# A change to a kernel

A Trainium2 kernel in Tile for eight cores. Each change is traced through the code before it is run; then its result is given, and at the end why.

## The kernel

This version passes the check below. Lines that stand in the diff are not repeated here, as marked.

~~~python
import ml_dtypes
import numpy as np
import concourse.bass as bass
from concourse import mybir
from concourse.libnrt import PhysicalAddress, logical_to_physical_core_id
from concourse.replica_groups import get_dma_mask_from_physical
BF = mybir.dt.bfloat16
FP = mybir.dt.float32
HF = mybir.dt.float16
ACTF = mybir.ActivationFunctionType
ALU = mybir.AluOpType
AX = mybir.AxisListType
ET = mybir.EngineType
def input_shard_spec():
    return {
        "x": (("core_a", "core_b", "hbm"), None, None),
        "cond_128": (("core_a", "core_b", "hbm"), None),
# ... lines 18 to 31 stand in the diff
    slopes = np.array([(2.0 ** (-0.25)) ** (i + 1) for i in range(32)], np.float32)
    q = np.arange(32)
    rel = (q[None, :] - q[:, None]).astype(np.float32)
    bias = slopes[None, :, None] * rel[:, None, :]
# ... lines 36 to 53 stand in the diff
    ):
        def sbt(name, shape, dt=BF):
            return sb.tile(shape, dt, name=name, tag=name)
        def ps(t, shape=(128, 512), dt=FP):
            return pp.tile(list(shape), dt, name=f"w{t}", tag=f"w{t}", bufs=2)
        def ps2(t):
            return pp.tile([128, 1024], FP, name=f"S{t}", tag=f"S{t}", bufs=1)
        def bc(ap, dim, n):
            a = ap.unsqueeze(dim)
# ... lines 63 to 182 stand in the diff
                    cs_ = slice(c * 128, (c + 1) * 128)
                    t_.matmul(pcT[:, cs_], lhsT=x[t][:, cs_], rhs=aggT[t][:].rearrange("p b o -> p (b o)"),
# ... lines 185 to 191 stand in the diff
                pkv = ps(t)
                for c in range(4):
                    t_.matmul(pkv[:, 0:128], lhsT=WkR[:, c, :], rhs=cT[:, c, :],
# ... lines 195 to 276 stand in the diff
                yT = sbt(f"yT{t}", [128, 4, 128])
                py = ps2(t)
                for c in range(4):
                    for tt in range(-1, 9):
                        for r in range(2):
                            rs = slice(64 * r, 64 * r + 64)
                            o = py[:, 512 * r + 66 * c:512 * r + 66 * c + 66]
                            if tt < 0:
                                t_.matmul(o, lhsT=ones[rs, :], rhs=dctx[t][rs, :], start=True, stop=False)
                            else:
                                t_.matmul(o, lhsT=xp[t][rs, c + tt:c + tt + 509:4], rhs=Wc[rs, tt, :],
                                          start=False, stop=(tt == 8))
                for r in range(2):
                    pv = py[:, 512 * r:512 * r + 264].rearrange("p (c n) -> p c n", c=4)
                    v.tensor_copy(ysr[t][:, :, 2 * r:2 * r + 2, 0], pv[:, :, 64:66])
                    s.copy(yT[:, :, 64 * r:64 * r + 64], pv[:, :, 0:64])
                st[t]["yT"] = yT
            def stage_router(t):
                pl = ps(t)
                for c in range(4):
                    t_.matmul(pl[:, 0:8], lhsT=ysr[t][:, c].rearrange("p b o -> p (b o)"), rhs=G[:, c, :],
                              start=(c == 0), stop=(c == 3))
                rm = sbt(f"rm{t}", [128, 1], FP)
                v.tensor_reduce(rm[:], pl[:, 0:8], AX.X, ALU.max, negate=True)
                re = sbt(f"re{t}", [128, 8], FP)
                rsum = sbt(f"rsum{t}", [128, 1], FP)
                s.activation(re[:], pl[:, 0:8], ACTF.Exp, bias=rm[:], accum_out=rsum[:])
                rr = sbt(f"rr{t}", [128, 1], FP)
                v.reciprocal(rr[:], rsum[:])
                co = sbt(f"co{t}", [128, 8, 64])
                v.tensor_scalar(co[:], bc(re[:], 2, 64), rr[:], None, ALU.mult)
                st[t]["co"] = co
            def stage_h(t):
                yT = st[t]["yT"]
                ph = ps(t)
                for n in range(4):
                    for c in range(4):
                        t_.matmul(ph[:, n * 128:(n + 1) * 128],
                                  lhsT=downc[:, c, n * 128:(n + 1) * 128], rhs=yT[:, c, :],
                                  start=(c == 0), stop=(c == 3))
                st[t]["ph"] = ph
            def stage_hs(t):
                ph, co = st[t]["ph"], st[t]["co"]
                pC = ps(t)
                for c in range(4):
                    t_.matmul(pC[:, 4 * c:4 * c + 4], lhsT=co[:, 2 * c:2 * c + 2, :].rearrange("p e r -> p (e r)"),
                              rhs=ident[:, 0:128:32], start=True, stop=True)
                Cc = sbt(f"Cc{t}", [128, 16], FP)
                v.tensor_copy(Cc[:], pC[:, 0:16])
                hs = sbt(f"hs{t}", [128, 4, 128])
                v.tensor_tensor(hs[:].rearrange("p c (b n) -> p (c b) n", b=4),
                                ph[:].rearrange("p (cb n) -> p cb n", n=32), bc(Cc[:], 2, 32), ALU.mult)
                st[t]["hs"] = hs
            def stage_base(t):
# ... lines 331 to 423 stand in the diff
            stage_base(0)
# ... lines 425 to 439 stand in the diff
~~~

## The check

Each version is built for the chip and then run in the instruction-level simulator with its race detector on. The run must end, and the outputs must be finite and agree with the reference within bounds. A version can fail by a data race, a semaphore race, a deadlock, NaN or inf, wrong values, a read of memory that it has not written, or a refusal by the build. The simulator fills memory that was never written with NaN and refuses most reads of bytes that still belong to an earlier tile. Tile gives a tile its slot at its first write; tiles of one tag take their slots in the order in which the code first writes them, while other ready work may be reordered; a deadlock over slots is found when the kernel is built.

## Change 1, to the kernel above

~~~diff
--- before.py
+++ after.py
@@ -18,14 +18,13 @@
     }
 def _const_tables():
     p = np.arange(128)
-    a = np.zeros((128, 338), np.float32)
+    a = np.zeros((128, 270), np.float32)
     a[:, 0:128] = np.eye(128)
-    a[:, 128:192] = (p[:, None] // 32) == (np.arange(64)[None, :] // 16)
-    a[:, 192:196] = (p[:, None] // 32) == np.arange(4)[None, :]
-    a[:, 196:204] = 0.25 * ((p[:, None] // 16) == np.arange(8)[None, :])
-    a[:, 204:208] = ((p[:, None] % 32) // 8) == np.arange(4)[None, :]
-    a[:, 208:210] = ((p[:, None] // 32) % 2) == np.arange(2)[None, :]
-    a[:, 210:338] = (p[:, None] % 32) == (p[None, :] % 32)
+    a[:, 128:132] = (p[:, None] // 32) == np.arange(4)[None, :]
+    a[:, 132:136] = 0.25 * (((p[:, None] // 16) % 4) == np.arange(4)[None, :])
+    a[:, 136:140] = ((p[:, None] % 32) // 8) == np.arange(4)[None, :]
+    a[:, 140:142] = ((p[:, None] // 32) % 2) == np.arange(2)[None, :]
+    a[:, 142:270] = (p[:, None] % 32) == (p[None, :] % 32)
     sel = np.zeros((8, 256), np.float32)
     for t in range(2):
         sel[:, 128 * t:128 + 128 * t] = np.arange(8)[:, None] == (4 * t + p[None, :] // 32)
@@ -36,18 +35,40 @@
     bias = np.where((q[None, :] <= q[:, None])[:, None, :], bias, -1e30)
     hi = bias.astype(ml_dtypes.bfloat16)
     lo = np.where(bias > -1e29, bias - hi.astype(np.float32), 0.0)
-    b = np.zeros((64, 1024), np.float32)
-    b[0:32, 0:1024] = hi.astype(np.float32).reshape(32, 1024)
-    b[32:64, 0:1024] = lo.reshape(32, 1024)
-    return tuple(z.astype(ml_dtypes.bfloat16) for z in (a, b, sel))
+    b = np.zeros((128, 512), np.float32)
+    for j in range(2):
+        hs = [8 * n + 4 * j + i for n in (0, 2, 1, 3) for i in range(4)]
+        b[64 * j:64 * j + 32] = hi.astype(np.float32)[:, hs].reshape(32, 512)
+        b[64 * j + 32:64 * j + 64] = lo[:, hs].reshape(32, 512)
+    def split3(z):
+        r = []
+        for _ in range(3):
+            w = z.astype(ml_dtypes.bfloat16).astype(np.float32)
+            r.append(w)
+            z = z - w
+        return np.stack(r)
+    c = np.zeros((70, 1152), np.float32)
+    for gq in range(8):
+        h = 8 * (0, 2, 1, 3)[gq % 4] + 4 * (gq // 4) + p // 32
+        k = p % 32
+        sl = slice(128 * gq, 128 * gq + 128)
+        c[0:16, sl] = np.arange(16)[:, None] == (4 * (gq % 4) + p // 32)[None, :]
+        c[32:64, sl] = q[:, None] == k[None, :]
+        c[64:67, sl] = split3((slopes[h] * k).astype(np.float32))
+        c[67:70, sl] = split3(-slopes[h])
+    c[32:64, 1024:] = np.where(q[:, None] > (p % 32)[None, :], -1e30, 0.0)
+    c[64:67, 1024:] = 1.0
+    c[67:70, 1024:] = (p % 32)[None, :]
+    return tuple(z.astype(ml_dtypes.bfloat16) for z in (a, b, sel, c))
 def kernel(tc, ins, outs):
     nc = tc.nc
     v, s, g, t_, y_ = nc.vector, nc.scalar, nc.gpsimd, nc.tensor, nc.sync
     out = outs[0]
-    ta, tb, ts = _const_tables()
+    ta, tb, ts, tl = _const_tables()
     ca_d = nc.inline_tensor(ta, name="const_a")
     cs_d = nc.inline_tensor(ts, name="const_s")
     cb_d = nc.inline_tensor(tb, name="const_b")
+    cl_d = nc.inline_tensor(tl, name="const_l")
     with (
         tc.tile_pool(name="sb", bufs=1) as sb,
         tc.tile_pool(name="psum", bufs=1, space=bass.MemoryType.PSUM) as pp,
@@ -63,120 +84,135 @@
             sh = list(a.shape)
             sh[dim] = n
             return a.broadcast_to(sh)
-        recv = [sbt(f"recv{t}", [128, 8, 512]) for t in range(2)]
-        osb = [sbt(f"osb{t}", [128, 512]) for t in range(2)]
-        condT_b, cond = sbt("condTb", [128, 8]), sbt("cond", [8, 128])
-        W0b, W1b = sbt("W0b", [128, 128]), sbt("W1b", [128, 128])
-        W0, W1, W2 = sbt("W0", [128, 128], FP), sbt("W1", [128, 128], FP), sbt("W2", [128, 8], FP)
-        b0, b1, b2 = sbt("b0", [128, 1], FP), sbt("b1", [128, 1], FP), sbt("b2", [128, 8], FP)
-        ca, cb, csel = sbt("ca", [128, 338]), sbt("cb", [64, 1024]), sbt("csel", [8, 256])
+        recv = [sbt("recv0", [128, 8, 512])] + [sbt(f"recv1{k}", [128, 8, 256]) for k in range(2)]
+        osb = [sbt("osb0", [128, 512])] + [sbt(f"osb1{k}", [128, 256]) for k in range(2)]
+        condT, cond = sbt("condT", [128, 8]), sbt("cond", [8, 128])
+        W0, W1b, W2b = sbt("W0", [128, 128]), sbt("W1b", [128, 128]), sbt("W2b", [128, 8])
+        W1, W2 = sbt("W1", [128, 128], FP), sbt("W2", [128, 8], FP)
+        b0, b1, b2 = sbt("b0", [1, 128]), sbt("b1", [1, 128]), sbt("b2", [1, 8])
+        ca, cb, csel = sbt("ca", [128, 270]), sbt("cb", [128, 512]), sbt("csel", [8, 256])
+        cl = sbt("cl", [70, 1152])
         p32 = sbt("p32", [32, 465])
         x = [sbt(f"x{t}", [128, 512]) for t in range(2)]
         Wq, Wkv, Wo = sbt("Wq", [128, 4, 512]), sbt("Wkv", [128, 4, 32]), sbt("Wo", [128, 4, 512])
         Worg, down, up = sbt("Worg", [128, 4, 512]), sbt("down", [128, 8, 4, 64]), sbt("up", [128, 4, 512])
         Wqf, keys = sbt("Wqf", [128, 512]), sbt("keys", [8, 128])
+        ones = sbt("ones", [128, 128])
+        xp = [sbt(f"xp{t}", [128, 520]) for t in range(2)]
+        ysr = [sbt(f"ysr{t}", [128, 4, 4, 32]) for t in range(2)]
         xr = ins["x"].rearrange("(t b) s h -> t (b s) h", t=2)
-        y_.dma_start(out=condT_b[:], in_=ins["cond_128"].rearrange("b d -> d b"))
-        y_.dma_start(out=W0b[:], in_=ins["L0_cond_W0"][:, :])
+        dum = sbt("dum", [128, 1], FP)
+        v.memset(dum[:], 0.0)
+        v.memset(ones[:], 1.0)
+        s.activation(dum[:], dum[:], ACTF.Gelu)
+        y_.dma_start(out=condT[:], in_=ins["cond_128"].rearrange("b d -> d b"))
+        y_.dma_start(out=W0[:], in_=ins["L0_cond_W0"][:, :])
+        y_.dma_start(out=b0[:], in_=ins["L0_cond_b0"][:].unsqueeze(0))
         y_.dma_start(out=W1b[:], in_=ins["L0_cond_W1"][:, :])
-        s.dma_start(out=p32[:, 0:256].rearrange("o (k i) -> o k i", k=8),
-                    in_=ins["L0_cond_weight"].rearrange("k o i one -> o k (i one)"))
-        s.dma_start(out=p32[:, 256:264], in_=ins["L0_cond_bias_k"].rearrange("k o -> o k"))
-        g.dma_start(out=b0[:], in_=ins["L0_cond_b0"][:].unsqueeze(1))
-        g.dma_start(out=W2[:], in_=ins["L0_cond_W2"][:, :])
-        g.dma_start(out=b1[:], in_=ins["L0_cond_b1"][:].unsqueeze(1))
-        g.dma_start(out=b2[:], in_=ins["L0_cond_b2"][:].partition_broadcast(128))
+        y_.dma_start(out=b1[:], in_=ins["L0_cond_b1"][:].unsqueeze(0))
+        g.dma_start(out=W2b[:], in_=ins["L0_cond_W2"][:, :])
+        g.dma_start(out=b2[:], in_=ins["L0_cond_b2"][:].unsqueeze(0))
+        g.dma_start(out=p32[:, 256:264], in_=ins["L0_cond_bias_k"].rearrange("k o -> o k"))
+        y_.dma_start(out=p32[:, 0:256].rearrange("o (k i) -> o k i", k=8),
+                     in_=ins["L0_cond_weight"].rearrange("k o i one -> o k (i one)"))
         y_.dma_start(out=ca[:], in_=ca_d[:, :])
         y_.dma_start(out=x[0][:], in_=xr[0])
         y_.dma_start(out=Wkv[:], in_=ins["L0_attn_Wkv"].rearrange("(c p) n -> p c n", p=128))
+        y_.dma_start(out=x[1][:], in_=xr[1])
+        y_.dma_start(out=cb[:], in_=cb_d[:, :])
         y_.dma_start(out=Wq[:], in_=ins["L0_attn_Wq"].rearrange("(c p) n -> p c n", p=128))
-        y_.dma_start(out=x[1][:], in_=xr[1])
         g.dma_start(out=p32[:, 264:336], in_=ins["L0_cond2_weight"].rearrange("o i t -> o (i t)"))
         g.dma_start(out=p32[:, 336:464], in_=ins["L0_cond2_c_weight"][:, :])
         g.dma_start(out=p32[:, 464:465], in_=ins["fside_S_0"][:].unsqueeze(1))
-        y_.dma_start(out=cb[:], in_=cb_d[:, :])
+        g.dma_start(out=cl[:], in_=cl_d[:, :])
+        y_.dma_start(out=Worg[:], in_=ins["L0_ffn_W_org"].rearrange("(c p) n -> p c n", p=128))
         g.dma_start(out=cond[:], in_=ins["cond_128"][:, :])
         g.dma_start(out=csel[:], in_=cs_d[:, :])
         g.dma_start(out=keys[:], in_=ins["L0_ffn_lora_keys"][:, :])
-        y_.dma_start(out=Wo[:], in_=ins["L0_attn_Wo"].rearrange("(c p) n -> p c n", p=128))
-        y_.dma_start(out=Worg[:], in_=ins["L0_ffn_W_org"].rearrange("(c p) n -> p c n", p=128))
+        wor = ins["L0_attn_Wo"].rearrange("(n m e) o -> n e m o", n=2, m=4)
+        for n in range(2):
+            y_.dma_start(out=Wo[64 * n:64 * n + 64], in_=wor[n])
+        y_.dma_start(out=Wqf[:], in_=ins["L0_ffn_Wq"][:, :])
         y_.dma_start(out=down[:].rearrange("p e c r -> p e (c r)"),
                      in_=ins["L0_ffn_lora_down"].rearrange("e (p c) r -> p e (c r)", c=4))
         y_.dma_start(out=up[:], in_=ins["L0_ffn_lora_up"].rearrange("(ch e) r o -> (e r) ch o", e=2))
-        y_.dma_start(out=Wqf[:], in_=ins["L0_ffn_Wq"][:, :])
         ident = ca[:, 0:128]
-        onesblk = ca[:, 128:192]
-        m4, m8, mg, m2 = ca[:, 192:196], ca[:, 196:204], ca[:, 204:208], ca[:, 208:210]
-        ind = ca[:, 210:338]
-        ones = sbt("ones", [128, 128])
-        g.memset(ones[:], 1.0)
-        xp = [sbt(f"xp{t}", [128, 520]) for t in range(2)]
-        ysr = [sbt(f"ysr{t}", [128, 4, 4, 32]) for t in range(2)]
-        for t in range(2):
-            g.memset(xp[t][:, 0:4], 0.0)
-            g.memset(xp[t][:, 516:520], 0.0)
-            g.memset(ysr[t][:], 0.0)
-        with tc.collective(replica_groups=[list(range(8))], shared_outs=[r[:] for r in recv], sems=2) as cc:
-            condT = sbt("condT", [128, 8], FP)
-            v.tensor_copy(condT[:], condT_b[:])
-            v.tensor_copy(W0[:], W0b[:])
+        m4, m8, mg, m2 = ca[:, 128:132], ca[:, 132:136], ca[:, 136:140], ca[:, 140:142]
+        ind = ca[:, 142:270]
+        with tc.collective(replica_groups=[list(range(8))], shared_outs=[r[:] for r in recv], sems=3) as cc:
+            p1 = ps(0)
+            t_.matmul(p1[:, 0:8], lhsT=W0[:], rhs=condT[:], start=True, stop=False)
+            t_.matmul(p1[:, 0:8], lhsT=b0[:], rhs=ones[0:1, 0:8], start=False, stop=True)
+            h1 = sbt("h1", [128, 8], FP)
+            s.activation(h1[:], p1[:, 0:8], ACTF.Gelu)
             v.tensor_copy(W1[:], W1b[:])
-            p1 = ps(0)
-            t_.matmul(p1[:, 0:8], lhsT=W0[:], rhs=condT[:], start=True, stop=True)
-            h1 = sbt("h1", [128, 8], FP)
-            s.activation(h1[:], p1[:, 0:8], ACTF.Gelu, bias=b0[:])
+            v.tensor_copy(W2[:], W2b[:])
             p2 = ps(1)
-            t_.matmul(p2[:, 0:8], lhsT=W1[:], rhs=h1[:], start=True, stop=True)
+            t_.matmul(p2[:, 0:8], lhsT=W1[:], rhs=h1[:], start=True, stop=False)
+            t_.matmul(p2[:, 0:8], lhsT=b1[:], rhs=ones[0:1, 0:8], start=False, stop=True)
             h2r = sbt("h2r", [128, 8, 32], FP)
-            s.activation(h2r[:], bc(p2[:, 0:8], 2, 32), ACTF.Gelu, bias=b1[:])
+            s.activation(h2r[:], bc(p2[:, 0:8], 2, 32), ACTF.Gelu)
+            s.activation(dum[:], dum[:], ACTF.Exp)
             p3 = ps(0)
             for t in range(2):
                 t_.matmul(p3[:, 8 * t:8 * t + 8],
                           lhsT=h2r[:, 4 * t:4 * t + 4, :].rearrange("p b o -> p (b o)"), rhs=W2[:],
-                          start=True, stop=True)
-            lg = sbt("lg", [128, 2, 8], FP)
-            v.tensor_tensor(lg[:], p3[:, 0:16].rearrange("p (t k) -> p t k", t=2), bc(b2[:], 1, 2), ALU.add)
-            lm = sbt("lm", [128, 2], FP)
-            v.tensor_reduce(lm[:], lg[:], AX.X, ALU.max)
-            v.tensor_tensor(lg[:], lg[:], bc(lm[:], 2, 8), ALU.subtract)
-            att = sbt("att", [128, 2, 8], FP)
-            s.activation(att[:], lg[:], ACTF.Exp)
-            ls = sbt("ls", [128, 2], FP)
-            v.tensor_reduce(ls[:], att[:], AX.X, ALU.add)
-            lr = sbt("lr", [128, 2], FP)
-            v.reciprocal(lr[:], ls[:])
-            v.tensor_tensor(att[:], att[:], bc(lr[:], 2, 8), ALU.mult)
+                          start=True, stop=False)
+                t_.matmul(p3[:, 8 * t:8 * t + 8], lhsT=ones[0:1, :], rhs=b2[:], start=False, stop=True)
             prep = ps(1)
             t_.matmul(prep[:, 0:264], lhsT=ind[0:32], rhs=p32[:, 0:264], start=True, stop=True)
+            lm = sbt("lm", [128, 2], FP)
+            v.tensor_reduce(lm[:], p3[:, 0:16].rearrange("p (t k) -> p t k", t=2), AX.X, ALU.max, negate=True)
+            att = sbt("att", [128, 2, 8], FP)
+            ls = sbt("ls", [128, 2], FP)
+            for t in range(2):
+                s.activation(att[:, t, :], p3[:, 8 * t:8 * t + 8], ACTF.Exp, bias=lm[:, t:t + 1],
+                             accum_out=ls[:, t:t + 1])
             prm = sbt("prm", [128, 264])
             v.tensor_copy(prm[:], prep[:, 0:264])
-            aggT, dagb = [], []
+            lr = sbt("lr", [128, 2], FP)
+            aggT, dagb, tmps = [], [], []
+            for t, e in ((0, v), (1, g)):
+                tmp = sbt(f"aggtmp{t}", [128, 8, 33], FP)
+                e.tensor_tensor(tmp[:, :, 0:32], prm[:, 0:256].rearrange("p (k i) -> p k i", k=8),
+                                bc(att[:, t, :], 2, 32), ALU.mult)
+                e.tensor_tensor(tmp[:, :, 32], prm[:, 256:264], att[:, t, :], ALU.mult)
+                tmps.append(tmp)
             for t in range(2):
-                tmp = sbt(f"aggtmp{t}", [128, 8, 33], FP)
-                v.tensor_tensor(tmp[:, :, 0:32], prm[:, 0:256].rearrange("p (k i) -> p k i", k=8),
-                                bc(att[:, t, :], 2, 32), ALU.mult)
-                v.tensor_tensor(tmp[:, :, 32], prm[:, 256:264], att[:, t, :], ALU.mult)
                 agg = sbt(f"agg{t}", [128, 33], FP)
-                v.tensor_reduce(agg[:], tmp[:].rearrange("p k i -> p i k"), AX.X, ALU.add)
+                v.tensor_reduce(agg[:], tmps[t][:].rearrange("p k i -> p i k"), AX.X, ALU.add)
+                if t == 0:
+                    v.reciprocal(lr[:], ls[:])
+                v.tensor_scalar(agg[:], agg[:], lr[:, t:t + 1], None, ALU.mult)
                 agt = sbt(f"agt{t}", [128, 32], FP)
                 v.transpose(agt[:], agg[:, 0:32])
                 ab = sbt(f"aggT{t}", [128, 4, 32], HF)
                 v.tensor_tensor(ab[:], bc(agt[:], 1, 4), bc(m4, 2, 32), ALU.mult)
                 aggT.append(ab)
                 db = sbt(f"dagb{t}", [128, 128], HF)
-                v.tensor_scalar(db[:], ident, agg[:, 32:33], None, ALU.mult)
+                s.activation(db[:], ident, ACTF.Copy, scale=agg[:, 32:33])
                 dagb.append(db)
             WkR = sbt("WkR", [128, 4, 128])
             for c in range(4):
                 g.tensor_copy(WkR[:, c, :].rearrange("p (h d) -> p h d", h=8), bc(Wkv[:, c, 0:16], 1, 8))
-            S = []
+            Rm = [[sbt(f"Rm{t}{j}", [70, 128]) for j in range(2)] for t in range(2)]
+            Vb = [sbt(f"Vb{t}", [128, 4, 68]) for t in range(2)]
             for t in range(2):
+                g.tensor_copy(Vb[t][:, :, 64:68], bc(m4, 1, 4))
+                for j in range(2):
+                    g.tensor_copy(Rm[t][j][:], cl[:, 1024:1152])
+            for t in range(2):
+                g.memset(xp[t][:, 0:4], 0.0)
+                g.memset(xp[t][:, 516:520], 0.0)
+                g.memset(ysr[t][:], 0.0)
+            S = [None, None]
+            st = [dict(), dict()]
+            def stage_sb(t):
                 sp = ps2(t)
                 for hf in range(2):
-                    t_.matmul(sp[:, hf * 512:(hf + 1) * 512], lhsT=ind[0:64],
-                              rhs=cb[:, hf * 512:(hf + 1) * 512], start=True, stop=False)
-                S.append(sp)
-            st = [dict(), dict()]
+                    t_.matmul(sp[:, hf * 512:(hf + 1) * 512], lhsT=ind[64 * hf:64 * hf + 64],
+                              rhs=cb[64 * hf:64 * hf + 64], start=True, stop=True, skip_group_check=True)
+                S[t] = sp
             def stage_a(t):
                 pcT = ps(t)
                 for c in range(4):
@@ -185,7 +221,8 @@
                               start=True, stop=False)
                     t_.matmul(pcT[:, cs_], lhsT=ones[:], rhs=dagb[t][:], start=False, stop=True)
                 cT = sbt(f"cT{t}", [128, 4, 128], HF)
-                s.copy(cT[:].rearrange("p c n -> p (c n)"), pcT[:])
+                s.copy(cT[:, 0:2].rearrange("p c n -> p (c n)"), pcT[:, 0:256])
+                v.tensor_copy(cT[:, 2:4].rearrange("p c n -> p (c n)"), pcT[:, 256:512])
                 st[t]["cT"] = cT
             def stage_kv(t):
                 cT = st[t]["cT"]
@@ -195,82 +232,95 @@
                               start=(c == 0), stop=(c == 3))
                 for c in range(4):
                     t_.matmul(pkv[:, 128:144], lhsT=cT[:, c, :], rhs=Wkv[:, c, 16:32], start=(c == 0), stop=(c == 3))
-                kR = sbt(f"kR{t}", [128, 128], HF)
-                v.tensor_copy(kR[:], pkv[:, 0:128])
+                Kb = sbt(f"Kb{t}", [128, 4, 4, 32], HF)
+                v.tensor_tensor(Kb[:], bc(pkv[:, 0:128].rearrange("p (b k) -> p b k", b=4), 2, 4),
+                                bc(bc(m8, 1, 4), 3, 32), ALU.mult)
                 Ve = sbt(f"Ve{t}", [128, 4, 16], HF)
                 v.tensor_tensor(Ve[:], bc(pkv[:, 128:144], 1, 4), bc(m4, 2, 16), ALU.mult)
-                Kb = sbt(f"Kb{t}", [128, 8, 128], HF)
-                g.tensor_tensor(Kb[:], bc(kR[:], 1, 8), bc(m8, 2, 128), ALU.mult)
                 st[t].update(Ve=Ve, Kb=Kb)
             def stage_q(t):
                 cT = st[t]["cT"]
                 pq = ps(t)
-                for n in range(4):
+                for i, n in enumerate((0, 2, 1, 3)):
                     for c in range(4):
-                        t_.matmul(pq[:, n * 128:(n + 1) * 128], lhsT=Wq[:, c, n * 128:(n + 1) * 128],
+                        t_.matmul(pq[:, i * 128:(i + 1) * 128], lhsT=Wq[:, c, n * 128:(n + 1) * 128],
                                   rhs=cT[:, c, :], start=(c == 0), stop=(c == 3))
                 qT = sbt(f"qT{t}", [128, 4, 128], HF)
                 s.copy(qT[:].rearrange("p c n -> p (c n)"), pq[:])
+                st[t].update(qT=qT)
+            def stage_v(t):
                 pv = ps(t)
                 t_.matmul(pv[:, 0:64], lhsT=ind, rhs=st[t]["Ve"][:].rearrange("p b d -> p (b d)"), start=True, stop=True)
-                Vb = sbt(f"Vb{t}", [128, 4, 4, 16])
-                v.tensor_tensor(Vb[:], bc(pv[:, 0:64].rearrange("p (b d) -> p b d", b=4), 2, 4),
+                v.tensor_tensor(Vb[t][:, :, 0:64].rearrange("p b (h d) -> p b h d", h=4),
+                                bc(pv[:, 0:64].rearrange("p (b d) -> p b d", b=4), 2, 4),
                                 bc(bc(m4, 1, 4), 3, 16), ALU.mult)
-                st[t].update(qT=qT, Vb=Vb)
             def stage_s(t):
                 qT, Kb = st[t]["qT"], st[t]["Kb"]
                 for n in range(4):
+                    for hf in range(2):
+                        for b in range(4):
+                            o = hf * 512 + n * 128
+                            t_.matmul(S[t][32 * b:32 * b + 32, o:o + 128],
+                                      lhsT=qT[64 * hf:64 * hf + 64, n, 32 * b:32 * b + 32],
+                                      rhs=Kb[64 * hf:64 * hf + 64, b].rearrange("p h k -> p (h k)"),
+                                      start=False, stop=True, skip_group_check=True)
+            def stage_stq(t):
+                qT, Kb = st[t]["qT"], st[t]["Kb"]
+                ST = [ps(t), ps(t)]
+                for b in range(4):
+                    for j in range(2):
+                        t_.matmul(ST[j][:].rearrange("p (n q) -> p n q", n=4)[:, :, 32 * b:32 * b + 32],
+                                  lhsT=Kb[64 * j:64 * j + 64, b].rearrange("p h k -> p (h k)"),
+                                  rhs=qT[64 * j:64 * j + 64, :, 32 * b:32 * b + 32],
+                                  start=(b == 0), stop=True, skip_group_check=True)
+                st[t]["ST"] = ST
+                st[t]["AT"] = [sbt(f"AT{t}{j}", [128, 4, 128]) for j in range(2)]
+            def stage_max(t, j):
+                mx = sbt(f"mx{t}{j}", [128, 16])
+                s3 = S[t][:].rearrange("p (h k) -> p h k", h=32)
+                with nc.allow_low_precision("row max rounded to bf16"):
+                    v.tensor_reduce(mx[:], s3[:, 16 * j:16 * j + 16], AX.X, ALU.max, negate=True)
+                st[t][f"mx{j}"] = mx
+            def stage_mt(t, j):
+                mx = st[t][f"mx{j}"]
+                pm = S[t][:, 512 * j:512 * j + 64].bitcast(BF)
+                t_.transpose(pm[0:16, 0:128], mx[:], ident)
+                s.copy(Rm[t][j][0:16, :], pm[0:16, 0:128])
+            def stage_exp(t, j):
+                ST, AT = st[t]["ST"][j], st[t]["AT"][j]
+                for k in range(4):
+                    gq = 4 * j + k
+                    t_.matmul(ST[:, 128 * k:128 * k + 128], lhsT=cl[:, 128 * gq:128 * gq + 128], rhs=Rm[t][j][:],
+                              start=False, stop=True, skip_group_check=True)
+                s.activation(AT[:].rearrange("p g n -> p (g n)"), ST[:], ACTF.Exp)
+            def stage_av(t, j):
+                AT = st[t]["AT"][j]
+                if j == 0:
+                    st[t]["pO"] = ps2(t)
+                    st[t]["oT"] = sbt(f"oT{t}", [128, 4, 128])
+                pO = st[t]["pO"]
+                for k in range(4):
                     for b in range(4):
-                        t_.matmul(S[t][32 * b:32 * b + 32, n * 256:(n + 1) * 256],
-                                  lhsT=qT[:, n, 32 * b:32 * b + 32], rhs=Kb[:, :, 32 * b:32 * b + 32],
-                                  start=False, stop=(n % 2 == 1))
-                mx = sbt(f"mx{t}", [128, 32])
-                s3 = S[t][:].rearrange("p (h k) -> p h k", h=32)
-                for hf in range(2):
-                    with nc.allow_low_precision("row max rounded to bf16"):
-                        v.tensor_reduce(mx[:, 16 * hf:16 * hf + 16], s3[:, 16 * hf:16 * hf + 16], AX.X, ALU.max, negate=True)
-                st[t]["mx"] = mx
-            def stage_exp(t):
-                mx = st[t]["mx"]
-                A = sbt(f"A{t}", [128, 1024])
-                for hf in range(2):
-                    t_.matmul(S[t][:, 512 * hf:512 * hf + 512], lhsT=ident, rhs=bc(mx[:, 16 * hf:16 * hf + 16], 2, 32),
-                              start=False, stop=True, skip_group_check=True)
-                    s.activation(A[:, 512 * hf:512 * hf + 512], S[t][:, 512 * hf:512 * hf + 512], ACTF.Exp)
-                st[t]["A"] = A
-            def stage_tr(t):
-                A = st[t]["A"]
-                pa = ps(t, (128, 1024), BF)
-                AT = sbt(f"AT{t}", [128, 8, 128])
-                for hf in range(2):
-                    for gq in range(4 * hf, 4 * hf + 4):
-                        t_.transpose(pa[:, gq * 128:(gq + 1) * 128], A[:, gq * 128:(gq + 1) * 128], ident)
-                    v.tensor_copy(AT[:, 4 * hf:4 * hf + 4].rearrange("p g n -> p (g n)"), pa[:, 512 * hf:512 * hf + 512])
-                st[t]["AT"] = AT
-            def stage_av(t):
-                AT, Vb = st[t]["AT"], st[t]["Vb"]
-                pd = ps2(t)
-                pD, pO = pd[:, 0:512], pd[:, 512:1024]
-                for gq in range(8):
-                    hf, ch = gq % 2, gq // 2
-                    t_.matmul(pD[64 * hf:64 * hf + 64, ch * 128:(ch + 1) * 128], lhsT=onesblk, rhs=AT[:, gq, :],
-                              start=True, stop=True, skip_group_check=True)
-                for b in range(4):
-                    for gq in range(8):
-                        hf, ch = gq % 2, gq // 2
-                        t_.matmul(pO[64 * hf:64 * hf + 64, ch * 128 + 32 * b:ch * 128 + 32 * b + 32],
-                                  lhsT=Vb[:, b].rearrange("p h d -> p (h d)"), rhs=AT[:, gq, 32 * b:32 * b + 32],
+                        t_.matmul(pO[32 * b:32 * b + 32, 512 * j + 68 * k:512 * j + 68 * k + 68],
+                                  lhsT=AT[:, k, 32 * b:32 * b + 32], rhs=Vb[t][:, b, :],
                                   start=True, stop=True, skip_group_check=True)
-                rD = sbt(f"rD{t}", [128, 512], FP)
-                s.activation(rD[:], pD, ACTF.Ln)
-                s.activation(rD[:], rD[:], ACTF.Exp, scale=-1.0)
-                oT = sbt(f"oT{t}", [128, 4, 128])
-                v.tensor_tensor(oT[:].rearrange("p c n -> p (c n)"), pO, rD[:], ALU.mult)
-                st[t]["oT"] = oT
+                po = pO[:, 512 * j:512 * j + 272].rearrange("p (g n) -> p g n", g=4)
+                rD = sbt(f"rD{t}{j}", [128, 4, 4], FP)
+                v.reciprocal(rD[:], po[:, :, 64:68])
+                on = sbt(f"on{t}{j}", [128, 256])
+                v.tensor_tensor(on[:].rearrange("p (g h d) -> p g h d", g=4, h=4),
+                                po[:, :, 0:64].rearrange("p g (h d) -> p g h d", h=4), bc(rD[:], 3, 16), ALU.mult)
+                st[t][f"on{j}"] = on
+            def stage_ot(t, j):
+                on, oT = st[t][f"on{j}"], st[t]["oT"]
+                pt = ps(t, (128, 1024), BF)
+                for k in range(2):
+                    t_.transpose(pt[:, 128 * k:128 * k + 128], on[:, 128 * k:128 * k + 128], ident)
+                s.copy(oT[:, j::2], pt[:, 0:256].rearrange("p (c n) -> p c n", c=2))
             def stage_o(t):
                 oT = st[t]["oT"]
                 px = ps(t)
-                for c in range(4):
+                for c in (0, 2, 1, 3):
                     t_.matmul(px[:], lhsT=oT[:, c, :], rhs=Wo[:, c, :], start=(c == 0), stop=(c == 3))
                 v.tensor_tensor(xp[t][:, 4:516], px[:], x[t][:], ALU.add)
             def stage_conv(t):
@@ -331,93 +381,129 @@
                 yT = st[t]["yT"]
                 po = ps2(t)
                 for c in range(4):
-                    t_.matmul(po[:, 0:512], lhsT=yT[:, c, :], rhs=WoT[:, c, :], start=(c == 0), stop=False)
+                    t_.matmul(po[:, 0:512], lhsT=yT[:, c, :], rhs=WoT[:, c, :], start=(c == 0), stop=(c == 3))
                 st[t]["po"] = po
             def stage_out(t):
                 po, hs = st[t]["po"], st[t]["hs"]
-                for c in range(4):
-                    t_.matmul(po[:, 0:512], lhsT=hs[:, c, :], rhs=up[:, c, :], start=False, stop=(c == 3))
-                v.tensor_tensor(osb[t][:], po[:, 0:512], xp[t][:, 4:516], ALU.add)
+                pieces = [(0, 0, 512)] if t == 0 else [(1, 0, 256), (2, 256, 512)]
+                for k, lo_, hi_ in pieces:
+                    for c in range(4):
+                        t_.matmul(po[:, lo_:hi_], lhsT=hs[:, c, :], rhs=up[:, c, lo_:hi_], start=False, stop=(c == 3),
+                                  skip_group_check=True)
+                    v.tensor_tensor(osb[k][:], po[:, lo_:hi_], xp[t][:, 4 + lo_:4 + hi_], ALU.add)
+            def send(pieces, first):
                 for arm in tc.SwitchCoreId([ET.Pool], n=128):
                     r = arm.logical % 8
                     root = logical_to_physical_core_id(arm.logical - r, arm.pa.node_id)
                     rpa = PhysicalAddress.from_phys(root)
-                    if r != 0:
-                        cc.remote_dma(recv[t][:, r], osb[t][:], pid=rpa.pnc, routing_id=rpa.rid,
-                                      dma_engine_mask=get_dma_mask_from_physical(arm.pa.phys, root),
-                                      remote_sem=cc.sems[t])
-                    else:
-                        if t == 0:
-                            cc.wait_entry_barrier(synchronizes=[])
-                        tot = sum(
-                            bin(get_dma_mask_from_physical(
-                                logical_to_physical_core_id(arm.logical + k, arm.pa.node_id), arm.pa.phys)).count("1")
-                            for k in range(1, 8))
-                        cc.wait_inc(cc.sems[t], tot, acquire=[recv[t][:]])
-            stage_a(0)
-            stage_a(1)
-            stage_kv(0)
-            stage_q(0)
-            stage_s(0)
-            stage_kv(1)
-            stage_q(1)
-            stage_exp(0)
-            stage_s(1)
-            stage_tr(0)
-            stage_exp(1)
-            prep2 = ps(1)
-            t_.matmul(prep2[:, 0:201], lhsT=ind[0:32], rhs=p32[:, 264:465], start=True, stop=True)
-            prm2 = sbt("prm2", [128, 201])
-            s.copy(prm2[:], prep2[:, 0:201])
-            E = sbt("convE", [128, 9, 4, 8])
-            wv = prm2[:, 0:72].rearrange("p (i t) -> p t i", i=8)
-            v.tensor_tensor(E[:], bc(wv, 2, 4), bc(bc(mg, 1, 9), 3, 8), ALU.mult)
-            ETr = sbt("convET", [128, 9, 32])
-            v.transpose(ETr[:].rearrange("p t o -> p (t o)"), E[:].rearrange("p t a b -> p (t a b)"))
-            Wc = sbt("Wc", [128, 9, 66])
-            v.tensor_tensor(Wc[:, :, 0:64].rearrange("p t (b o) -> p t b o", b=2), bc(ETr[:], 2, 2),
-                            bc(bc(m2, 1, 9), 3, 32), ALU.mult)
-            wsum = sbt("wsum", [128, 9], FP)
-            v.tensor_reduce(wsum[:], ETr[:], AX.X, ALU.add)
-            v.tensor_tensor(Wc[:, :, 64:66], bc(wsum[:], 2, 2), bc(m2, 1, 9), ALU.mult)
-            dctx = []
-            for t in range(2):
+                    for k in pieces:
+                        if r != 0:
+                            cc.remote_dma(recv[k][:, r], osb[k][:], pid=rpa.pnc, routing_id=rpa.rid,
+                                          dma_engine_mask=get_dma_mask_from_physical(arm.pa.phys, root),
+                                          remote_sem=cc.sems[k])
+                        else:
+                            if first and k == pieces[0]:
+                                cc.wait_entry_barrier(synchronizes=[])
+                            tot = sum(
+                                bin(get_dma_mask_from_physical(
+                                    logical_to_physical_core_id(arm.logical + q, arm.pa.node_id), arm.pa.phys)).count("1")
+                                for q in range(1, 8))
+                            cc.wait_inc(cc.sems[k], tot, acquire=[recv[k][:]])
+            def prep_conv():
+                prep2 = ps(1)
+                t_.matmul(prep2[:, 0:201], lhsT=ind[0:32], rhs=p32[:, 264:465], start=True, stop=True)
+                prm2 = sbt("prm2", [128, 201])
+                s.copy(prm2[:], prep2[:, 0:201])
+                E = sbt("convE", [128, 9, 4, 8])
+                wv = prm2[:, 0:72].rearrange("p (i t) -> p t i", i=8)
+                g.tensor_tensor(E[:], bc(wv, 2, 4), bc(bc(mg, 1, 9), 3, 8), ALU.mult)
+                ETr = sbt("convET", [128, 9, 32])
+                v.transpose(ETr[:].rearrange("p t o -> p (t o)"), E[:].rearrange("p t a b -> p (t a b)"))
+                Wc = sbt("Wc", [128, 9, 66])
+                g.tensor_tensor(Wc[:, :, 0:64].rearrange("p t (b o) -> p t b o", b=2), bc(ETr[:], 2, 2),
+                                bc(bc(m2, 1, 9), 3, 32), ALU.mult)
+                wsum = sbt("wsum", [128, 9], FP)
+                v.tensor_reduce(wsum[:], ETr[:], AX.X, ALU.add)
+                g.tensor_tensor(Wc[:, :, 64:66], bc(wsum[:], 2, 2), bc(m2, 1, 9), ALU.mult)
+                return prm2, Wc
+            def prep_ctx(t):
                 pr = ps(t)
                 t_.matmul(pr[:, 0:128], lhsT=csel[:, 128 * t:128 * t + 128], rhs=cond[:], start=True, stop=True)
                 cj = sbt(f"cj{t}", [128, 128], FP)
                 v.tensor_tensor(cj[:], pr[:, 0:128], prm2[:, 72:200], ALU.mult)
                 cs = sbt(f"cs{t}", [128, 1], FP)
                 v.tensor_reduce(cs[:], cj[:], AX.X, ALU.add)
-                v.tensor_tensor(cs[:], cs[:], prm2[:, 200:201], ALU.add)
+                g.tensor_tensor(cs[:], cs[:], prm2[:, 200:201], ALU.add)
                 dc = sbt(f"dctx{t}", [128, 66])
                 for r in range(2):
                     rs = slice(64 * r, 64 * r + 64)
-                    v.tensor_scalar(dc[rs, 0:64], ident[rs, rs], cs[rs], None, ALU.mult)
-                v.tensor_scalar(dc[:, 64:66], m2, cs[:], None, ALU.mult)
-                dctx.append(dc)
-            pk = ps(1)
-            t_.matmul(pk[:, 0:8], lhsT=keys[:], rhs=ident[0:8, 0:8], start=True, stop=True)
-            kT = sbt("kT", [128, 8])
-            v.tensor_copy(kT[:], pk[:, 0:8])
-            pg = ps(1)
-            for c in range(4):
-                t_.matmul(pg[:, 8 * c:8 * c + 8], lhsT=Wqf[:, c::4], rhs=kT[:], start=True, stop=True)
-            G = sbt("G", [128, 4, 8])
-            v.tensor_scalar(G[:].rearrange("p c e -> p (c e)"), pg[:, 0:32], float(1.0 / (32.0 * np.sqrt(128.0))), None, ALU.mult)
+                    g.tensor_scalar(dc[rs, 0:64], ident[rs, rs], cs[rs], None, ALU.mult)
+                g.tensor_scalar(dc[:, 64:66], m2, cs[:], None, ALU.mult)
+                return dc
+            def prep_router():
+                pk = ps(1)
+                t_.matmul(pk[:, 0:8], lhsT=keys[:], rhs=ident[0:8, 0:8], start=True, stop=True)
+                kT = sbt("kT", [128, 8])
+                s.copy(kT[:], pk[:, 0:8])
+                pg = ps(1)
+                for c in range(4):
+                    t_.matmul(pg[:, 8 * c:8 * c + 8], lhsT=Wqf[:, c::4], rhs=kT[:], start=True, stop=True)
+                G = sbt("G", [128, 4, 8])
+                s.activation(G[:].rearrange("p c e -> p (c e)"), pg[:, 0:32], ACTF.Copy,
+                             scale=float(1.0 / (32.0 * np.sqrt(128.0))))
+                return G
+            WoT = sbt("WoT", [128, 4, 512])
+            def prep_wot(c, t, eng):
+                pw = ps(t, (128, 1024), BF)
+                for oc in range(4):
+                    t_.transpose(pw[:, oc * 128:(oc + 1) * 128], Worg[:, oc, c::4], ident)
+                eng(WoT[:, c, :], pw[:, 0:512])
+            stage_a(0)
+            stage_sb(0)
+            stage_a(1)
+            stage_kv(0)
+            stage_sb(1)
+            stage_q(0)
+            stage_kv(1)
+            stage_v(0)
+            stage_s(0)
+            stage_stq(0)
+            stage_q(1)
+            stage_max(0, 0)
+            stage_v(1)
+            stage_max(0, 1)
+            stage_mt(0, 0)
+            stage_s(1)
+            stage_exp(0, 0)
+            stage_mt(0, 1)
+            stage_stq(1)
+            stage_max(1, 0)
+            stage_exp(0, 1)
+            stage_max(1, 1)
+            stage_av(0, 0)
+            stage_mt(1, 0)
+            stage_av(0, 1)
+            stage_exp(1, 0)
+            stage_mt(1, 1)
+            stage_ot(0, 0)
+            stage_exp(1, 1)
+            stage_ot(0, 1)
+            prm2, Wc = prep_conv()
+            dctx = [prep_ctx(t) for t in range(2)]
+            stage_av(1, 0)
+            stage_o(0)
+            prep_wot(0, 0, v.tensor_copy)
+            stage_av(1, 1)
+            G = prep_router()
             downc = sbt("downc", [128, 4, 512])
             for c in range(4):
                 g.tensor_copy(downc[:, c, :].rearrange("p (e r) -> p e r", e=8), down[:, :, c, :])
-            WoT = sbt("WoT", [128, 4, 512])
-            for c in range(4):
-                pw = ps(c % 2, (128, 1024), BF)
-                for oc in range(4):
-                    t_.transpose(pw[:, oc * 128:(oc + 1) * 128], Worg[:, oc, c::4], ident)
-                s.copy(WoT[:, c, :], pw[:, 0:512])
-            stage_av(0)
-            stage_tr(1)
-            stage_o(0)
-            stage_av(1)
+            stage_ot(1, 0)
+            prep_wot(1, 0, s.copy)
+            stage_ot(1, 1)
             stage_conv(0)
+            prep_wot(2, 0, s.copy)
+            prep_wot(3, 0, s.copy)
             stage_o(1)
             stage_router(0)
             stage_h(0)
@@ -425,15 +511,16 @@
             stage_conv(1)
             stage_hs(0)
             stage_out(0)
+            send([0], True)
             stage_router(1)
             stage_h(1)
             stage_base(1)
             stage_hs(1)
             stage_out(1)
+            send([1, 2], False)
         o4 = out.rearrange("(r t b) s h -> t (b s) r h", r=8, t=2)
-        for t in range(2):
-            for arm in tc.SwitchCoreId([ET.SP], n=128):
-                if arm.logical % 8 == 0:
-                    y_.dma_start(out=o4[t][:, 0], in_=osb[t][:])
-                    y_.dma_start(out=o4[t][:, 1:4], in_=recv[t][:, 1:4])
-                    y_.dma_start(out=o4[t][:, 4:8], in_=recv[t][:, 4:8])
+        for arm in tc.SwitchCoreId([ET.SP], n=128):
+            if arm.logical % 8 == 0:
+                for k, t, lo_, hi_ in ((0, 0, 0, 512), (1, 1, 0, 256), (2, 1, 256, 512)):
+                    y_.dma_start(out=o4[t][:, 0, lo_:hi_], in_=osb[k][:])
+                    y_.dma_start(out=o4[t][:, 1:8, lo_:hi_], in_=recv[k][:, 1:8])
~~~

### Trace

1. Hunks in order.
 - Tables: `a` shrinks to 270 columns, `b` becomes [128, 512], and a new `c` [70, 1152] is added.
 - Tiles: `recv` and `osb` become three pieces. `b0`, `b1` and `b2` become bf16 rows. `cl`, `Rm` and `dum` are new.
 - DMA queues are reordered, and `Wo` loads in two halves.
 - Conditioning: biases enter by K=1 matmuls, and normalization moves after the reduce.
 - Attention: `S` is kept for the maxima only. Transposed scores go to two `w{t}` banks, and AV produces numerator and denominator together.
 - `stage_out` splits for t=1, `send` is separate with `sems=3`, prep becomes functions, and the stages and output stores are reordered.

2. Table columns. 128:132 is `m4`, 132:136 `m8`, 136:140 `mg`, 140:142 `m2`, and 142:270 `ind`. The slices in the kernel match, and 142+128=270 fills `a`. In `b`, `hi[:, hs]` is [32,16,32], reshaped to [32,512]. In `c`, `split3` of a 128-vector gives [3,128], which fits rows 64:67 and 67:70. Rows 16:32 stay zero in both column parts.

3. Are the new bf16 bias loads legal on `y_`? A cast would need GpSimd. Printed loads with no cast already put `L0_cond_W0` and `L0_cond_W1` into bf16 tiles from `y_`, while the old FP bias tiles went through `g`, which can cast. That fits bf16 inputs, but the dtype of `L0_cond_b0` is not printed, so a small risk remains.

4. Conditioning matmuls. `p1` gets K=128 with start, then `b0` [1,128] by `ones[0:1, 0:8]` with start=False. Its bits are set, so it adds. `p2` is the same, an fp32 product followed by a bf16 one. In `p3`, t=0 opens and closes columns 0:8, then t=1 starts on columns 8:16. That start clears bits, not data, and columns 0:8 get no more additions. `ones` comes from `v.memset(ones[:], 1.0)` ahead of use. `lm` is negated, so `bias=lm` gives exp(x−max). `ls` is filled for both t before `v.reciprocal(lr[:], ls[:])`. Since `agg` is linear in `att`, scaling all 33 columns by `lr` equals the old order.

5. GpSimd operands. `e.tensor_tensor` with e=g reads `prm` and `att`, and `prep_conv` and `prep_ctx` read `prm2`, `mg`, `m2`, `ETr`, `wsum`, `ident` and `cs`. All are SBUF tiles, so the no-PSUM rule holds. `s.activation(db[:], ident, ACTF.Copy, scale=agg[:, 32:33])` uses a per-partition scale, which the Trainium skill's ScalarE page allows generally. It states no exclusion for Copy, so a builder check there cannot be wholly excluded.

6. `S`. `stage_sb` hf=0 uses rows 0:64 into bank 0, and hf=1 uses rows 64:128 into bank 1, each setting bits on all 512 columns. Could `stage_s` put two row tiles in one bank? `o = hf * 512 + n * 128`: hf=0, n=0 covers columns 0:128; hf=1, n=3 covers 896:1024. Row tile hf writes bank hf only. The PSUM page's row-tile collision is therefore kept apart, and start=False adds to the bias.

7. Head order. Position i of `qT` is chunk n of (0,2,1,3), and partition half j holds heads 8n+4j..+3. `Kb[p,b,h,k]` masks by (p//16)%4==h and scales by 0.25. `S` column 512j+128i+32h+k is thus head 8n+4j+h, exactly `hs`. The `c` formula for gq=4j+i yields the same head. For gq=5: 8·2+4=20 upward; `hs` for j=1, i=1 also gives 20.

8. `ST`. b=0 starts, clearing the bank and writing columns 128n..+31. b=1, 2 and 3 find clear bits and overwrite their own columns. ST[j] takes row tile j alone at this stage. `stage_exp` then adds K=70 products over all 128 columns of each group. Row selection gives −max. Rows 32:64 give −1e30 when k>q, and rows 64:70 give slope·k − slope·q, equal to `rel`. Does K=70 into ST[1] overlap an earlier 64-row tile still running? Its rhs waits on `Rm`, which comes from the `t_.transpose` in `stage_mt`. K=70 does not fit in a 64-row tile, so it is not in the tiling mode of the `stage_stq` matmuls. For t=1, `stage_mt(1, 0)` also follows `stage_stq(1)`. No same-mode tile pair remains.

9. `Rm`: `g.tensor_copy` writes all 70 rows from `cl`, then `s.copy` replaces rows 0:16. `pm` views 64 fp32 columns as 128 bf16. Input `mx`, output and identity are bf16, so the transpose writes a legal dtype with even runs. It overwrites bank j only after `tensor_reduce` read it, by a tracked dependence. Nothing later adds to those S columns.

10. PSUM slots. Tag w0 runs p1, p3, pcT, pkv, pq, pv, ST0, ST1, and next the `stage_ot(0, 0)` tile. Both ST tiles end in exp(0,0) and exp(0,1), which precede it and need no w0 tile. In w1, `prep2` is the first request after ST0 and ST1, written after exp(1,1). Tag S0 runs sp, pO, py, po: `stage_av(0, 0)` follows `stage_mt(0, 1)`. S1 likewise follows `stage_mt(1, 1)`. Late in w0 come pl, ph, pC: pl ends before pC while ph is held, so two slots suffice. No cycle forms.

11. AV. k=0, b=0 writes partitions 0:32, columns 0:68; k=3, b=3, j=1 writes partitions 96:128, columns 716:784. Later starts in the same quadrant clear bits only. Columns 64:68 are the row sums through `m4`, positive because the diagonal is unmasked. Each DVE operation takes one PSUM tensor. `on` column 64g+16h+d transposes into c=j+2k, with half hh holding chunk n=k+2hh. `Wo` half hh, m=c has row 256hh+64(j+2k)+e = 128n+64j+e, the same feature. Both c halves are written before `stage_o`.

12. `stage_out`, t=1. Piece 2 writes columns 256:512 of the bank whose columns 0:256 DVE is reading. The same-bank pair of engines is serialized by the framework's bank tracking, which covers a collision. Base bits are set, so start=False adds. The split `cT` reads by ScalarE and VectorE share a bank and rest on that same ordering.

13. `send`. Pieces 1 and 2 use `cc.sems[1]` and `cc.sems[2]`, and `sems=3` covers index 2. Each root wait sums seven masks, one transfer per sender per piece. The generator's `q` leaves piece `k` alone. The final stores read `recv[k][:, 1:8]`, all acquired. Slot 0 is never read.

14. Closure names: `prm2`, `Wc`, `dctx`, `G`, `downc` and `WoT` are bound before the stages that call them.

15. Weighing. The riskiest new access is the K=70 accumulation onto `ST`. It is closed by `start=(b == 0)` leaving every bit set, and by matching head orders. The remaining doubts are the input dtype and Copy with a tile scale, both build refusals without printed support. No fault was found, and the forecast is a pass.

Verdict before the run: it passes the check (chance of passing: 82 in 100).

### Result

The version passed the check.

## Why change 1 passed

A near version produced NaN or inf:

~~~text
concourse.bass_interp.WorkerFailure: Worker process crashed during simulation: 1 (exit code 1), 2 (exit code 1), 3 (exit code 1), 4 (exit code 1), 5 (exit code 1), 6 (exit code 1), 7 (exit code 1), 8 (exit code 1)
Worker 1 raised bass_rust.NonfiniteError: dt.float32@w0_359_set:[[512, 128], [1, 512]]_acted has 1 nonfinite elements, 0.00152587890625%
(The other workers' errors are in this exception's `raised`, and on stderr.)
~~~

From that version to this one:

~~~diff
--- before.py
+++ after.py
@@ -273,5 +273,5 @@
                                   lhsT=Kb[64 * j:64 * j + 64, b].rearrange("p h k -> p (h k)"),
                                   rhs=qT[64 * j:64 * j + 64, :, 32 * b:32 * b + 32],
-                                  start=True, stop=True, skip_group_check=True)
+                                  start=(b == 0), stop=True, skip_group_check=True)
                 st[t]["ST"] = ST
                 st[t]["AT"] = [sbt(f"AT{t}{j}", [128, 4, 128]) for j in range(2)]
@@ -382,5 +382,5 @@
                 po = ps2(t)
                 for c in range(4):
-                    t_.matmul(po[:, 0:512], lhsT=yT[:, c, :], rhs=WoT[:, c, :], start=(c == 0), stop=False)
+                    t_.matmul(po[:, 0:512], lhsT=yT[:, c, :], rhs=WoT[:, c, :], start=(c == 0), stop=(c == 3))
                 st[t]["po"] = po
             def stage_out(t):
~~~

The delicate place is the accumulation of scores and bias in `ST`. In `stage_stq` four matmuls, b = 0 to 3, write 32 query columns in each of four groups, over 128 partitions of one bank. Later `stage_exp` adds −max, mask and slope terms with `start=False`.

The PSUM page gives the deciding rule: a start clears the written-bits of the whole bank on every quadrant it writes, leaving the data. A matmul without start adds where the bit is set and overwrites where it is clear.

With `start=(b == 0)` one clear comes first. The products for b = 1, 2 and 3 overwrite clear columns and set their bits, so all 512 columns can be added to.

The near version had `start=True` on every b. After b = 3 only its 128 columns kept their bits. On the other 384 the later term replaced Q·K, leaving exp(bias − max), which overflows when a row maximum is negative enough. The message fits: one element of 128 × 512 = 65,536 is 0.0015259 percent, in an fp32 tile of tag `w0` marked "acted". That this is an `ST` tile of t = 0 is likely; the message does not name the line. The other hunk changes only a stop flag, which the same page measures as having no observable effect on hardware; the message above does not come from it.

The trace in hindsight. Step 8 decided it: one start at b = 0, later products overwriting clear bits, then the `stage_exp` sum. Step 15 rightly named that access the riskiest and `start=(b == 0)` the line that closes it.

One detail in step 8 is false: "slope·k − slope·q, equal to `rel`". The code sets `rel` to k − q, so the rows give slope times `rel`, the unmasked value of `bias`; the conclusion stands.

The pass settles for the checker the two doubts left open: the bf16 bias rows loaded on `y_` (step 3, resting on an unprinted dtype) and Copy with a tile scale (step 5). It settles neither on a chip. Steps 10 and 12 rested partly on the framework's slot and bank ordering.

To carry over. When several matmuls fill disjoint columns of one PSUM bank in the same quadrants and a later matmul adds onto them, check that only the first one issued there carries start, because each further start clears the bits of the columns already written.
